# A change to a kernel

A Trainium2 kernel in raw Bass. Each change is traced through the code before it is run; then its result is given, and at the end why.

## The inputs

The reference program's inputs, by name, type and shape:

~~~text
x: float32 [64, 128, 256]
ctx_1024: float32 [64, 128, 256]
g_xattn: float32 [2]
g_ffn: float32 [2]
L0_xattn_W_qkv: float32 [256, 768]
L0_xattn_W_proj: float32 [256, 256]
L0_xattn_b_proj: float32 [256]
L0_ffn_router_w: float32 [8, 256]
L0_ffn_w1: float32 [8, 256, 1024]
L0_ffn_b1: float32 [8, 1024]
L0_ffn_w2: float32 [8, 1024, 256]
L0_ffn_b2: float32 [8, 256]
L1_xattn_wq: float32 [256, 256]
L1_xattn_wk: float32 [256, 256]
L1_xattn_wv: float32 [256, 256]
L1_xattn_wo: float32 [256, 256]
L1_ffn_gate_W: float32 [256, 4]
L1_ffn_gate_b: float32 [4]
L1_ffn_W1: float32 [4, 256, 256]
L1_ffn_b1: float32 [4, 256]
L1_ffn_g1: float32 [4, 256]
L1_ffn_be1: float32 [4, 256]
L1_ffn_W2: float32 [4, 256, 256]
L1_ffn_b2: float32 [4, 256]
L1_ffn_g2: float32 [4, 256]
L1_ffn_be2: float32 [4, 256]
~~~

## The kernel

This version passes the check below. Parts that the changes do not touch are left out, as marked.

~~~python
from contextlib import ExitStack
import concourse.bass as bass
from concourse import mybir
P = 128
ALU = mybir.AluOpType
ACT = mybir.ActivationFunctionType
AX_X = mybir.AxisListType.X
F32 = mybir.dt.float32
F32R = mybir.dt.float32r
BF16 = mybir.dt.bfloat16
I32 = mybir.dt.int32
U32 = mybir.dt.uint32
LN_EPS = 1e-5
class At:
    def __init__(self, pair, off, span=2):
        if isinstance(pair, int):
            pair, off = 0, span * pair + off
        self.pair, self.off, self.span = pair, off, span
    def __add__(self, n):
        return At(self.pair, self.off + n, self.span)
    def __sub__(self, n):
        return At(self.pair, self.off - n, self.span)
    @property
    def known(self):
        return isinstance(self.pair, int)
    @property
    def begun(self):
        return not self.known or self.off >= 0
    @property
    def at_edge(self):
        return self.known and self.off >= 0
    @property
    def parity(self):
        return self.off % 2
    def times(self, n, plus=0):
        return self.pair * (self.span * n) + (self.off * n + plus)
    def ring(self, count, n, plus=0):
        assert self.known or self.span % count == 0
        return self.pair * (self.span // count * n) + ((self.off // count) * n + plus)
    def within(self, count):
        return not self.known or 0 <= self.off < count
class Signal:
    def __init__(self, sem, per=1, base=0):
        self.sem, self.per, self.base = sem, per, base
    def after(self, batches):
        return Signal(self.sem, self.per, self.base + batches * self.per)
    def of(self, b):
        return self.sem
    def at(self, b, nth=None):
        return b.times(self.per, self.base + (self.per if nth is None else nth))
class Arrival:
    def __init__(self, sems, per=1, base=0):
        self.sems, self.per, self.base = sems, per, base
    def after(self, batches):
        return Arrival(self.sems, self.per, self.base + batches // len(self.sems) * 16 * self.per)
    def of(self, b):
        return self.sems[b.off % len(self.sems)]
    def at(self, b):
        return b.ring(len(self.sems), 16 * self.per, self.base + 16 * self.per)
def run_steps(eng, count, lead, tail, warm, step, span=2, start=None):
    if span is None:
        for s in range(-lead if start is None else start, count + tail):
            step(At(0, s, 8))
        return
    first = -(-warm // span) * span
    last = (count - lead) // span * span
    for s in range(-lead if start is None else start, first):
        step(At(0, s, span))
    with eng.Fori(first // span, last // span) as turn:
        for n in range(span):
            step(At(turn, n, span))
    for s in range(last, count + tail):
        step(At(0, s, span))
def flamingo_gated(nc, x, ctx_in, consts, gates, wq, wk, wv, wp, b_proj, router, w1_0, b1_0, w2_0, b2_0,
                   gate_w, gate_w_first, w1_1, w1_first_1, b2_1, g1_1, be1_1, w2_1, g2_1, be2_1, out):
    B, S, D = x.shape
    C = D // P
    H = 16
    DH = D // H
    N = B * S
    E0 = w1_0.shape[0]
    F0 = b1_0.shape[2] * P
    FC = F0 // P
    CAP = -(-3 * N // (2 * E0))
    G = 256
    GT = G // P
    BLOCKS = CAP // G
    NH = (N - E0) // G + E0
    OUT_BLOCKS = (E0 - 1) * BLOCKS + NH
    E1 = w1_1.shape[2]
    SOFT = float(DH) ** -0.5
    HP = 4
    FAR = float(1 << 20)
    assert S == P and C == 2 and DH == 16 and CAP % G == 0 and B % 8 == 0
    LEAD, TAIL, WARM, SPAN = 4, (13, 6), 16, 8
    CH = 4
    ATTENTION_WORDS = 18432
    QK_AT, PROB_AT = 7950, 12558
    PARTS = 4
    ZERO_PARTS = 12
    LAST_WEIGHTS, LAST_SPLIT = 2, 7
    F_AFTER = 67
    FIRST_WEIGHTS, FIRST_SPLIT, SPLIT_PARTS = 1, 5, 8
    assert E0 * CAP // P % ZERO_PARTS == 0
    es = ExitStack()
    with es:
        def sb(name, shape, dt=F32):
            return es.enter_context(nc.sbuf_tensor(name, shape, dt))
        def sem(name):
            return es.enter_context(nc.semaphore(name))
        def signal(name, per=1):
            return Signal(sem(name), per)
        def arrival(name, per=1, ring=2):
            return Arrival([sem(f"{name}_{n}") for n in range(ring)], per)
        x1_d = nc.dram_tensor("x1_d", (B, S, D), F32, kind="Internal").ap()
        x2_d = nc.dram_tensor("x2_d", (B, S, D), F32, kind="Internal").ap()
        x3_d = nc.dram_tensor("x3_d", (B, S, D), F32, kind="Internal").ap()
        slots_d = nc.dram_tensor("slots_d", (E0 * CAP, D), F32, kind="Internal").ap()
        eo_d = nc.dram_tensor("eo_d", (OUT_BLOCKS * G, D), F32, kind="Internal").ap()
        ps = es.enter_context(nc.psum_tensor("ps", [P, 8, 512], F32))
# ... lines 121 to 129 left out
        neg_half = cst[:, 276:277]
# ... lines 131 to 134 left out
        at = 288
# ... lines 136 to 144 left out
        pool_tick = sb("pool_tick", [1, 1])
        dve_tick = sb("dve_tick", [1, 1])
        v_aug = sb("v_aug", [P, 2, H, 32])
        nmax = sb("nmax", [P, 2, 4, 32])
        nmax_x = sb("nmax_x", [P, 2, 4, P], F32R)
        base = sb("base", [P, E0])
        onehot = sb("onehot", [P, CH + 1, E0], BF16)
        slot_all = sb("slot_all", [P, B], I32)
        wgt_all = sb("wgt_all", [P, B])
        w_q = sb("w_q", [P, C, D])
        w_k = sb("w_k", [P, C, D])
        w_vp = sb("w_vp", [P, C, D])
        wv_hi = sb("wv_hi", [P, C, D], F32R)
        wv_lo = sb("wv_lo", [P, C, D], F32R)
        wp_hi = sb("wp_hi", [P, C, D], F32R)
        wp_lo = sb("wp_lo", [P, C, D], F32R)
        bp_g = sb("bp_g", [P, D])
        w_r = sb("w_r", [P, C, E0])
        phase = es.enter_context(ExitStack())
        def psb(name, shape, dt=F32):
            return phase.enter_context(nc.sbuf_tensor(name, shape, dt))
        x_in = psb("x_in", [P, 8, D])
        c_t = psb("c_t", [P, 4, C, P])
        c_hi = psb("c_hi", [P, 2, C, P], F32R)
        c_lo = psb("c_lo", [P, 2, C, P], F32R)
        y_in = psb("y_in", [P, 4, D])
        slot_in = psb("slot_in", [P, 4, 1], I32)
        rows8 = psb("rows8", [P, 8, D])
        x2 = xh2 = rows8
        st1 = psb("st1", [P, 6])
        mv1 = psb("mv1", [P, 2])
        rs1 = psb("rs1", [P, 2])
        xh = psb("xh", [P, D])
        x_t = psb("x_t", [P, C, P])
        x2_t = psb("x2_t", [P, C, P])
        qk = psb("qk", [P, 4, 4, P])
# ... lines 181 to 187 left out
        o_t = psb("o_t", [P, 2, C, P])
        o_hi = psb("o_hi", [P, 2, C, P], F32R)
        o_lo = psb("o_lo", [P, 2, C, P], F32R)
        x1 = psb("x1", [P, 4, D])
        st2 = psb("st2", [P, 6])
        mv2 = psb("mv2", [P, 2])
        rs2 = psb("rs2", [P, 2])
# ... lines 195 to 216 left out
        hid_hi = psb("hid_hi", [P, FC, G], F32R)
# ... lines 218 to 281 left out
        fmv = psb("fmv", [P, 2])
        frs = psb("frs", [P, 4])
# ... lines 284 to 314 left out
        def signals(prefix, arrivals, counts):
            named = {name: arrival(prefix + name, per) for name, per in arrivals.items()}
            named.update({name: signal(prefix + name, per) for name, per in counts.items()})
            return named
# ... lines 319 to 353 left out
        def pick(t, b):
            if b.known:
                return t[b.off]
            v = t[bass.ds(b.times(1), 1)]
            return v.rearrange("a p n -> p (a n)") if len(t.shape) == 3 else v.rearrange("a p t n -> p (a t) n")
        def token(t, b, n=1):
            return t[:, b.off:b.off + n] if b.known else t[:, bass.ds(b.times(1), n)]
        def chunk(b):
            assert b.off % CH == 0 and b.span % CH == 0
            return At(b.pair, b.off // CH, b.span // CH)
        def row(t, b):
            if b.known:
                return t[b.off]
            return t[bass.ds(b.times(1), 1)].rearrange("a p n -> p (a n)")
        block = es.enter_context(nc.Block())
        @block.sync
        def _(sp):
# ... lines 371 to 376 left out
            def expert_at(g):
                return sp.value_load(expert_of[0:1, g.off:g.off + 1], min_val=0, max_val=E0 - 1) if g.off else 0
            def block_at(g):
                return sp.value_load(block_of[0:1, g.off:g.off + 1], min_val=0, max_val=E0 * BLOCKS - 1) if g.off else 0
            def out_at(g):
                return sp.value_load(out_of[0:1, g.off:g.off + 1], min_val=0, max_val=OUT_BLOCKS - 1) if g.off else 0
            def weights(g):
                if (g - 2).begun:
                    sp.wait_ge(z["wh_done"].of(g - 2), z["wh_done"].at(g - 2))
                    sp.wait_ge(z["wl_done"].of(g - 2), z["wl_done"].at(g - 2))
                e = bass.ds(expert_at(g), 1)
                raw = w_raws[g.parity]
                sp.dma_start(raw[:, 0:C * F0], w1_0[e].rearrange("e p c f -> p (e c f)")).then_inc(z["w_came"].of(g), 16)
                sp.dma_start(raw[:, C * F0:2 * C * F0], w2_0[e].rearrange("e p c f -> p (e c f)")).then_inc(z["w_came"].of(g), 16)
                if (g - 3).begun:
                    sp.wait_ge(z["eo_done"].of(g - 3), z["eo_done"].at(g - 3))
                sp.dma_start(b1_in[:, g.off % 3, :], b1_0[e].rearrange("e p c -> p (e c)")).then_inc(z["w_came"].of(g), 16)
                sp.dma_start(b2_in[:, g.off % 3, :], b2_0[e].rearrange("e p c -> p (e c)")).then_inc(z["w_came"].of(g), 16)
            def layer1_weights():
                sp.wait_ge(s_padded, 3)
                for dst, src in ((w1f, w1_1), (w2f, w2_1), (gw_in, gate_w), (gw_first, gate_w_first), (w1_first, w1_first_1), (b2_raw, b2_1), (g1_in, g1_1),
                                 (be1_in, be1_1), (g2_in, g2_1), (be2_in, be2_1)):
                    sp.dma_start(dst[0:E1] if dst is be2_in else dst[:], src).then_inc(s_fw, 16)
            def attention_weights(n):
                for dst, src in ((w_q, wq), (w_k, wk), (w_vp, wv)):
                    sp.dma_start(dst[:], src[n]).then_inc(s_w[n], 16)
            def fstep(s):
                b = s + 4
                if b.within(B):
                    if (b - 8).begun:
                        sp.wait_ge(f["summed"].of(b - 8), f["summed"].at(b - 8))
                    if s.known and s.off < B + TAIL[1] - F_AFTER:
                        sp.wait_ge(y1["x1_stored"].of(b), y1["x1_stored"].at(b))
                    sp.dma_start(x3[:, b.off % 8, :], row(x3_d, b)).then_inc(f["x3_came"].of(b), 16)
                b = s - 4
                if b.within(B):
                    sp.wait_ge(f["mix"].of(b), f["mix"].at(b))
                    sp.dma_start(row(out, b), x4[:, b.parity, :]).then_inc(f["x4_stored"].of(b), 16)
            for n in range(2):
# ... lines 416 to 459 left out
                if n == 0:
# ... lines 461 to 465 left out
                    def slots(g):
                        if (g - 3).begun:
                            sp.wait_ge(z["g_turned"].of(g - 3), z["g_turned"].at(g - 3))
                        sp.dma_start(xg[:, g.off % 3], slots_v[bass.ds(block_at(g), 1)].rearrange("g p t d -> p (g t) d"))\
                            .then_inc(z["xg_came"].of(g), 16)
# ... lines 471 to 473 left out
                    slots(At(0, 1))
                    sp.wait_ge(y["pr_done"].of(At(0, B - 1)), y["pr_done"].at(At(0, B - 1)))
                    weights(At(0, 1))
                    attention_weights(1)
                    for n_g in range(NH):
                        g = At(0, n_g)
                        if (g + 2).within(NH):
                            slots(g + 2)
                            weights(g + 2)
                        sp.wait_ge(z["eo_done"].of(g), z["eo_done"].at(g))
                        sp.dma_start(eo_v[bass.ds(out_at(g), 1)].rearrange("g p t d -> p (g t) d"), eo[:, g.parity])\
                            .then_inc(z["eo_stored"].of(g), 16)
                    for g in (NH - 2, NH - 1):
                        sp.wait_ge(z["eo_stored"].of(At(0, g)), z["eo_stored"].at(At(0, g)))
            run_steps(sp, B, 4, 5, 11, fstep, SPAN, start=B + TAIL[1] - F_AFTER)
            for b in (B - 2, B - 1):
                sp.wait_ge(f["x4_stored"].of(At(0, b)), f["x4_stored"].at(At(0, b)))
        @block.gpsimd
        def _(pool):
            def carrier():
                nc.gpsimd.tensor_tensor(pool_tick[:], neg_half[0:1], neg_half[0:1], ALU.mult)
            pool.memset(ones_bf[:], 1.0).then_inc(s_set, 1)
            pool.memset(base[:], 0.0).then_inc(s_set, 1)
            pool.memset(v_aug[:], 0.0).then_inc(s_vz, 1)
            pool.wait_ge(s_vz, 1)
            pool.memset(v_aug[:, :, :, DH:DH + 1], 1.0).then_inc(s_set, 1)
            def fstep(s):
                b = s - 2
                if b.within(B):
                    st = f["k_rstd"]
                    pool.wait_ge(f["k_stats"].of(b), f["k_stats"].at(b))
                    if (b - 1).begun:
                        pool.wait_ge(f["u_scaled"].of(b - 1), f["u_scaled"].at(b - 1))
                    nc.gpsimd.tensor_tensor(k_rs[:, 1, :], k_mv[:, :, 1], neg_half.to_broadcast([P, E1]), ALU.pow).then_inc(st.sem, 1)
                    pool.wait_ge(f["gwt_done"].of(b), f["gwt_done"].at(b))
                    pool.wait_ge(st.of(b), st.at(b, 1))
                    nc.gpsimd.tensor_tensor(k_rw[:], k_rs[:, 1, :], gw8[:, b.parity, 0:E1], ALU.mult).then_inc(st.sem, 1)
                b = s + 1
                if b.within(B):
                    st = f["rstd"]
                    pool.wait_ge(f["st"].of(b), f["st"].at(b))
                    if (b - 1).begun:
                        pool.wait_ge(f["xf_done"].of(b - 1), f["xf_done"].at(b - 1))
                    nc.gpsimd.tensor_tensor(frs[:, 1:2], fmv[:, 1:2], neg_half, ALU.pow).then_inc(st.sem, 1)
                    pool.wait_ge(st.of(b), st.at(b, 1))
                    nc.gpsimd.tensor_tensor(frs[:, 3:4], fmv[:, 0:1], frs[:, 1:2], ALU.mult).then_inc(st.sem, 1)
                b = s - 1
                if b.within(B):
                    pool.wait_ge(f["gate_mix"].of(b), f["gate_mix"].at(b))
                    if (b - 2).begun:
                        pool.wait_ge(f["gw_turned"].of(b - 2), f["gw_turned"].at(b - 2))
                    nc.gpsimd.tensor_tensor(gw8[:, b.parity, 0:E1], gwa[:], gwb[:], ALU.add).then_inc(f["gwt_done"].sem, 1)
                b = s
                if b.within(B):
                    st = f["h_rstd"]
                    pool.wait_ge(f["h_stats"].of(b), f["h_stats"].at(b))
                    if (b - 1).begun:
                        pool.wait_ge(f["z_act"].of(b - 1), f["z_act"].at(b - 1))
                    nc.gpsimd.tensor_tensor(h_rs[:, 1, :], h_mv[:, :, 1], neg_half.to_broadcast([P, E1]), ALU.pow).then_inc(st.sem, 1)
                b = s - 2
                if b.within(B):
                    pool.wait_ge(f["u_scaled"].of(b), f["u_scaled"].at(b))
                    if (b - 1).begun:
                        pool.wait_ge(f["summed"].of(b - 1), f["summed"].at(b - 1))
                    nc.gpsimd.tensor_tensor(u2s[:], u2g[:, b.parity, 0:2, :], u2g[:, b.parity, 2:4, :], ALU.add).then_inc(f["halved"].sem, 1)
                b = s - 2
                if b.within(B):
                    pool.wait_ge(f["halved"].of(b), f["halved"].at(b))
                    nc.gpsimd.tensor_tensor(u2t[:], u2s[:, 0, :], u2s[:, 1, :], ALU.add).then_inc(f["summed"].sem, 1)
                    pool.wait_ge(f["summed"].of(b), f["summed"].at(b, 1))
                    nc.gpsimd.tensor_tensor(rest[:, b.parity, :], u2t[:], x3[:, b.off % 8, :], ALU.add).then_inc(f["summed"].sem, 1)
                b = s - 3
                if b.within(B):
                    pool.wait_ge(f["summed"].of(b), f["summed"].at(b))
                    pool.wait_ge(f["mixed_done"].of(b), f["mixed_done"].at(b))
                    if (b - 2).begun:
                        pool.wait_ge(f["x4_stored"].of(b - 2), f["x4_stored"].at(b - 2))
                    nc.gpsimd.tensor_tensor(x4[:, b.parity, :], rest[:, b.parity, :], mixed[:, b.parity, :], ALU.add).then_inc(f["mix"].sem, 1)
            for n in range(2):
                y = sy[n]
                def masked(dst, src):
                    return nc.gpsimd.tensor_tensor(dst, src.unsqueeze(2).to_broadcast([P, 2, 2, P]),
                                                   head_mask.unsqueeze(1).unsqueeze(3).to_broadcast([P, 2, 2, P]), ALU.mult)
                def rstd(stats, mv, rs, steps, b):
                    pool.wait_ge(stats.of(b), stats.at(b))
                    if (b - 1).begun:
                        pool.wait_ge(steps.of(b - 1), steps.at(b - 1))
                    nc.gpsimd.tensor_tensor(rs[:, 0:1], mv[:, 1:2], eps, ALU.add).then_inc(steps.sem, 1)
                    pool.wait_ge(steps.of(b), steps.at(b, 1))
                    nc.gpsimd.tensor_tensor(rs[:, 1:2], rs[:, 0:1], neg_half, ALU.pow).then_inc(steps.sem, 1)
                def step(s):
                    b = s + 1
                    if b.within(B):
                        if (b - 1).begun:
                            pool.wait_ge(y["xh_done"].of(b - 1), y["xh_done"].at(b - 1))
                        rstd(y["n1_stats"], mv1, rs1, y["n1_rstd"], b)
                    b = s - 5
                    if n == 0 and b.within(B):
                        if (b - 1).begun:
                            pool.wait_ge(y["xh2_done"].of(b - 1), y["xh2_done"].at(b - 1))
                        rstd(y["n2_stats"], mv2, rs2, y["n2_rstd"], b)
                    b = s + 4
                    if n == 1 and b.within(B):
                        if (b - 4).begun:
                            pool.wait_ge(y["x2_done"].of(b - 4), y["x2_done"].at(b - 4))
                        nc.gpsimd.tensor_copy(slot_in[:, b.off % 4, :], token(slot_all, b)).then_inc(y["slot_read"].sem, 1)
                        pool.wait_ge(y["slot_read"].of(b), y["slot_read"].at(b))
                        if not b.known:
                            carrier()
                        pool.indirect_dma_start(
                            out=y_in[:, b.off % 4, :], out_offset=None, in_=eo_d[0:E0 * CAP, :],
                            in_offset=bass.IndirectOffsetOnAxis(ap=slot_in[:, b.off % 4, 0:1], axis=0),
                            bounds_check=E0 * CAP - 1, oob_is_err=False).then_inc(y["y_came"].of(b), 16)
                    b = s - 1
                    if n == 0 and b.within(B):
                        pool.wait_ge(y["xh_done"].of(b), y["xh_done"].at(b))
                        if b.known and b.off == 0:
                            pool.wait_ge(s_bias, 1)
                        nc.gpsimd.tensor_tensor(x_in[:, b.off % 8, :], x_in[:, b.off % 8, :], bp_g[:], ALU.add)\
                            .then_inc(y["res_biased"].sem, 1)
                    b = s - 4
                    if b.within(B):
                        pool.wait_ge(y["o_t_done"].of(b), y["o_t_done"].at(b))
                        if (b - 2).begun:
                            pool.wait_ge(y["pr_done"].of(b - 2), y["pr_done"].at(b - 2))
                        nc.gpsimd.tensor_tensor(o_lo[:, b.parity], o_t[:, b.parity], o_hi[:, b.parity], ALU.subtract)\
                            .then_inc(y["o_lo_done"].sem, 1)
                    b = s
                    if b.within(B):
                        if (b - 2).begun:
                            pool.wait_ge(y["s1_done"].of(b - 2), y["s1_done"].at(b - 2))
                        pool.wait_ge(y["qk_out"].of(b), y["qk_out"].at(b, 1))
                        masked(km_r[:, b.parity], qk[:, b.off % 4, 2:4, :]).then_inc(y["km_done"].sem, 1)
                        if (b - 2).begun:
                            pool.wait_ge(y["s2_done"].of(b - 2), y["s2_done"].at(b - 2))
                        masked(qm[:, b.parity], qk[:, b.off % 4, 0:2, :]).then_inc(y["qm_done"].sem, 1)
# ... lines 610 to 625 left out
                            out=slots_d, out_offset=bass.IndirectOffsetOnAxis(ap=slot_s[:, chunk(b - j).parity, j:j + 1], axis=0),
                            in_=xh2[:, b.off % 8, :], in_offset=None,
                            bounds_check=E0 * CAP - 1, oob_is_err=False).then_inc(y["scattered"].of(b), 16)
                    if n == 1 and s.known and s.off >= F_AFTER - 4:
                        fstep(At(0, s.off - F_AFTER))
                run_steps(pool, B, LEAD, TAIL[n], WARM, step, None)
                if n == 0:
                    for b in range(B - 8, B):
                        pool.wait_ge(y["scattered"].of(At(0, b)), y["scattered"].at(At(0, b)))
                    for g in (NH - 2, NH - 1):
                        pool.wait_ge(z["eo_stored"].of(At(0, g)), z["eo_stored"].at(At(0, g)))
            run_steps(pool, B, 4, 4, 11, fstep, SPAN, start=B + TAIL[1] - F_AFTER)
        @block.scalar
        def _(act):
            act.wait_ge(s_cst, 48)
            nc.scalar.activation(g_t[:], g_in[:], ACT.Tanh).then_inc(s_tanh, 1)
            act.wait_ge(s_tanh, 1)
            act.wait_ge(s_bp, 16)
            nc.scalar.activation(bp_g[:], bp_g[:], ACT.Copy, scale=g_t[:, 0:1]).then_inc(s_bias, 1)
            def fstep(s):
                b = s + 1
                if b.within(B):
                    act.wait_ge(f["rstd"].of(b), f["rstd"].at(b))
                    if (b - 8).begun:
                        act.wait_ge(f["mixed_done"].of(b - 8), f["mixed_done"].at(b - 8))
                    nc.scalar.activation(xf[:, b.off % 8, 0:D], x3[:, b.off % 8, :], ACT.Identity, scale=frs[:, 1:2], bias=frs[:, 3:4])\
                        .then_inc(f["xf_done"].sem, 1)
                    act.wait_ge(f["x_turned"].of(b), f["x_turned"].at(b))
                    if (b - 2).begun:
                        act.wait_ge(f["gates_done"].of(b - 2), f["gates_done"].at(b - 2))
                    nc.scalar.activation(xft_hi[:, b.parity].rearrange("p c k -> p (c k)"), ps[:, 0, 0:D], ACT.Copy)\
                        .then_inc(f["x_hi_done"].sem, 1)
                b = s - 2
                if b.within(B):
                    act.wait_ge(f["u_done"].of(b), f["u_done"].at(b))
                    act.wait_ge(f["k_rstd"].of(b), f["k_rstd"].at(b))
                    for e in range(E1):
                        nc.scalar.activation(u2g[:, b.parity, e, :], u2g[:, b.parity, e, :], ACT.Copy, scale=k_rw[:, e:e + 1])\
                            .then_inc(f["u_scaled"].sem, 1)
                b = s
                if b.within(B):
                    act.wait_ge(f["h_rstd"].of(b), f["h_rstd"].at(b))
                    if (b - 2).begun:
                        act.wait_ge(f["z_turned"].of(b - 2), f["z_turned"].at(b - 2))
                    for e in range(E1):
                        nc.scalar.activation(z1[:, b.parity, e, :], ps[:, 2 + e // 2, (e % 2) * D:(e % 2 + 1) * D], ACT.Copy,
                                             scale=h_rs[:, 1, e:e + 1]).then_inc(f["z_act"].sem, 1)
                    act.wait_ge(f["gate_steps"].of(b), f["gate_steps"].at(b))
                    if (b - 1).begun:
                        act.wait_ge(f["gate_mix"].of(b - 1), f["gate_mix"].at(b - 1))
                    nc.scalar.activation(gexp[:], gdiff[:], ACT.Exp).then_inc(f["gexp_done"].sem, 1)
                b = s - 2
                if b.within(B):
                    act.wait_ge(f["gw_turned"].of(b), f["gw_turned"].at(b))
                    if (b - 2).begun:
                        act.wait_ge(f["be_done"].of(b - 2), f["be_done"].at(b - 2))
                    nc.scalar.activation(gw8_t[0:E1, b.parity, :], ps[0:E1, 1, 0:P], ACT.Copy).then_inc(f["gw_t_done"].sem, 1)
                b = s
                if b.within(B):
                    if (b - 2).begun:
                        act.wait_ge(f["down1_done"].of(b - 2), f["down1_done"].at(b - 2))
                    for e in range(E1):
                        if e % 2 == 0:
                            act.wait_ge(f["z_turned"].of(b), f["z_turned"].at(b, e // 2 + 1))
                        for c in range(C):
                            nc.scalar.activation(a_t[:, b.parity, e, c, :], ps[:, 4 + e // 2, (e % 2 * 2 + c) * P:(e % 2 * 2 + c + 1) * P],
                                                 ACT.Relu, scale=g1_in[:, e, c:c + 1], bias=be1_in[:, e, c:c + 1])\
                                .then_inc(f["a_done"].sem, 1)
            for n in range(2):
# ... lines 695 to 697 left out
                def step(s):
# ... lines 699 to 713 left out
                    if b.within(B):
                        act.wait_ge(y["o2_done"].of(b), y["o2_done"].at(b))
                        if (b - 2).begun:
                            act.wait_ge(y["o_lo_done"].of(b - 2), y["o_lo_done"].at(b - 2))
                        if (b - 2).begun:
                            act.wait_ge(y["pr_done"].of(b - 2), y["pr_done"].at(b - 2))
                        nc.scalar.activation(o_t[:, b.parity].rearrange("p a k -> p (a k)"), b4[:, 0:D], ACT.Copy).then_inc(y["o_t_done"].sem, 1)
                        nc.scalar.activation(o_hi[:, b.parity].rearrange("p a k -> p (a k)"), b4[:, 0:D], ACT.Copy).then_inc(y["o_t_done"].sem, 1)
                    b = s - 3
                    if b.within(B):
# ... lines 724 to 797 left out
                    def split_weights(g):
                        act.wait_ge(z["w_came"].of(g), z["w_came"].at(g))
                        if (g - 2).begun:
                            act.wait_ge(z["down_done"].of(g - 2), z["down_done"].at(g - 2))
                        for k in range(PARTS):
                            cols = slice(k * 4096 // PARTS, (k + 1) * 4096 // PARTS)
                            nc.scalar.activation(w_hl[:, g.parity, 0, cols], w_raws[g.parity][:, cols], ACT.Copy).then_inc(z["wh_done"].sem, 1)
                    def turned(g):
                        for c in range(C):
                            act.wait_ge(z["g_turned"].of(g), z["g_turned"].at(g, c + 1))
                            if c == 0:
                                if (g - 2).begun:
                                    act.wait_ge(z["up_done"].of(g - 2), z["up_done"].at(g - 2))
                            nc.scalar.activation(xgt_hi[:, g.parity, c, :], ps[:, 6 + c, 0:G], ACT.Copy)\
                                .then_inc(z["xg_hi_done"].sem, 1)
# ... lines 813 to 990 left out
                    def projections(w, part, src):
                        for m in range(C):
                            for c in range(C):
                                mm = pe.matmul(b5[:, (part + m) * P:(part + m + 1) * P], w[:, c, m * P:(m + 1) * P],
                                               src[:, c, :], start=(c == 0), stop=(c == C - 1))
                        return mm
# ... lines 997 to 1070 left out
                        mm.then_inc(y["pr_done"].sem, 1)
# ... lines 1072 to 1092 left out
                    def turn(g):
                        pe.wait_ge(z["xg_came"].of(g), z["xg_came"].at(g))
                        if (g - 1).begun:
                            pe.wait_ge(z["xg_lo_done"].of(g - 1), z["xg_lo_done"].at(g - 1))
                        for c in range(C):
                            for t in range(GT):
                                mm = pe.transpose(ps[:, 6 + c, t * P:(t + 1) * P], xg[:, g.off % 3, t, c * P:(c + 1) * P], ident)
                            mm.then_inc(z["g_turned"].sem, 1)
# ... lines 1101 to 1136 left out
        def _(dve):
            def carrier():
                dve.memset(dve_tick[:], 0.0)
# ... lines 1140 to 1148 left out
            def stats(banks, st, sig, done, b, half):
                dve.wait_ge(done.of(b), done.at(b, half + 1))
                for e in (2 * half, 2 * half + 1):
                    nc.vector.bn_stats(st[:, e, :], ps[:, banks + half, (e % 2) * D:(e % 2 + 1) * D]).then_inc(sig.sem, 1)
            def stats_in_all(st, mv, sig, b):
                dve.wait_ge(sig.of(b), sig.at(b, E1))
                if not b.known:
                    carrier()
                for e in range(E1):
                    nc.vector.bn_aggr(mv[:, e, :], st[:, e, :]).then_inc(sig.sem, 1)
                dve.wait_ge(sig.of(b), sig.at(b, 2 * E1))
                nc.vector.tensor_scalar(mv[:, :, 1], mv[:, :, 1], eps, None, ALU.add).then_inc(sig.sem, 1)
            def out_of_psum(b, half):
                if (b - 2).begun:
                    dve.wait_ge(f["halved"].of(b - 2), f["halved"].at(b - 2))
                two = slice(2 * half, 2 * half + 2)
                nc.vector.tensor_tensor(u2g[:, b.parity, two, :].rearrange("p e n -> p (e n)"), ps[:, 6 + half, :],
                                        g2_in[:, two, :].rearrange("p e n -> p (e n)"), ALU.mult).then_inc(f["u_done"].sem, 1)
            def fstep(s):
# ... lines 1168 to 1193 left out
                if b.within(B):
# ... lines 1195 to 1197 left out
                    nc.vector.scalar_tensor_tensor(out=mixed[:, b.parity, :], in0=xf[:, b.off % 8, 0:D], scalar=g_t[:, 3:4],
                                                   in1=ps[:, 1, 256:512], op0=ALU.mult, op1=ALU.add).then_inc(f["mixed_done"].sem, 1)
                b = s
                if b.within(B):
# ... lines 1202 to 1212 left out
                    if (b - 1).begun:
                        dve.wait_ge(f["gexp_done"].of(b - 1), f["gexp_done"].at(b - 1))
                    nc.vector.tensor_scalar(gdiff[:], gtop[:, 1:2], gtop[:, 0:1], None, ALU.subtract).then_inc(gs.sem, 1)
                b = s + 1
                if b.within(B):
                    dve.wait_ge(f["x_hi_done"].of(b), f["x_hi_done"].at(b))
                    nc.vector.tensor_tensor(xft_lo[:, b.parity].rearrange("p c k -> p (c k)"), ps[:, 0, 0:D],
                                            xft_hi[:, b.parity].rearrange("p c k -> p (c k)"), ALU.subtract).then_inc(f["x_lo_done"].sem, 1)
                b = s - 1
                if b.within(B):
# ... lines 1223 to 1225 left out
                if b.within(B):
                    dve.wait_ge(f["x3_came"].of(b), f["x3_came"].at(b))
                    if (b - 1).begun:
                        dve.wait_ge(f["rstd"].of(b - 1), f["rstd"].at(b - 1))
                    nc.vector.bn_stats(fst[:], x3[:, b.off % 8, :]).then_inc(f["st"].sem, 1)
                    dve.wait_ge(f["st"].of(b), f["st"].at(b, 1))
                    if not b.known:
                        carrier()
                    nc.vector.bn_aggr(fmv[:], fst[:]).then_inc(f["st"].sem, 1)
                    dve.wait_ge(f["st"].of(b), f["st"].at(b, 2))
                    nc.vector.tensor_scalar(fmv[:, 1:2], fmv[:, 1:2], eps, None, ALU.add).then_inc(f["st"].sem, 1)
                    nc.vector.tensor_scalar(fmv[:, 0:1], fmv[:, 0:1], -1.0, None, ALU.mult).then_inc(f["st"].sem, 1)
                b = s - 1
                if b.within(B):
# ... lines 1240 to 1244 left out
            for n in range(2):
                y = sy[n]
                dve.wait_ge(s_wv[n], 1)
                nc.vector.tensor_tensor(wv_lo[:], w_vp[:], wv_hi[:], ALU.subtract).then_inc(s_wv[n], 1)
                def step(s):
                    b = s - 1
# ... lines 1251 to 1265 left out
                    if n == 0 and b.within(B):
                        dve.wait_ge(y["n2_rstd"].of(b), y["n2_rstd"].at(b))
                        if (b - 8).begun:
                            dve.wait_ge(y["scattered"].of(b - 8), y["scattered"].at(b - 8))
                        nc.vector.tensor_scalar(xh2[:, b.off % 8, :], x1[:, b.off % 4, :], mv2[:, 0:1], rs2[:, 1:2], ALU.subtract, ALU.mult)\
                            .then_inc(y["xh2_done"].sem, 1)
                    b = s - 1
                    if b.within(B):
                        dve.wait_ge(y["max_turned"].of(b), y["max_turned"].at(b))
                        if (b - 2).begun:
                            dve.wait_ge(y["s2_done"].of(b - 2), y["s2_done"].at(b - 2))
                        nc.vector.tensor_tensor(nmax_x[:, b.parity], b7[:, 0:P].unsqueeze(1).to_broadcast([P, 4, P]),
                                                row_mask.unsqueeze(2).to_broadcast([P, 4, P]), ALU.mult).then_inc(y["nmax_done"].sem, 1)
                    b = s - 12
                    if n == 0 and b.off % CH == 0 and b.within(B):
                        c = chunk(b)
                        st = y["slots_steps"]
                        dve.wait_ge(st.of(c), st.at(c, 2))
                        nc.vector.tensor_scalar(kept[:], pos[:], float(CAP), None, ALU.is_le).then_inc(st.sem, 1)
                        nc.vector.tensor_scalar(posc[:], pos[:], float(CAP), -1.0, ALU.min, ALU.add).then_inc(st.sem, 1)
                        dve.wait_ge(st.of(c), st.at(c, 4))
                        nc.vector.reciprocal(p8[:], den8[:]).then_inc(st.sem, 1)
                        dve.wait_ge(st.of(c), st.at(c, 6))
                        nc.vector.tensor_scalar(far[:], kept[:], -FAR, FAR, ALU.mult, ALU.add).then_inc(st.sem, 1)
                        nc.vector.tensor_tensor(slot_f[:], ecap[:], posc[:], ALU.add).then_inc(st.sem, 1)
                        dve.wait_ge(st.of(c), st.at(c, 7))
                        nc.vector.scalar_tensor_tensor(out=token(wgt_all, b, CH), in0=p8[:], scalar=g_t[:, 2:3], in1=kept[:],
                                                       op0=ALU.mult, op1=ALU.mult).then_inc(st.sem, 1)
                        dve.wait_ge(st.of(c), st.at(c, 9))
                        nc.vector.tensor_copy(token(slot_all, b, CH), slot_f[:]).then_inc(st.sem, 1)
                        nc.vector.tensor_tensor(slot_s[:, c.parity, :], slot_f[:], far[:], ALU.add).then_inc(st.sem, 1)
                        dve.wait_ge(st.of(c), st.at(c, 12))
                    b = s - 11
                    if n == 0 and b.off % CH == 0 and b.within(B):
                        c = chunk(b)
                        st = y["slots_steps"]
                        dve.wait_ge(y["cum_read"].of(c), y["cum_read"].at(c))
                        nc.vector.tensor_tensor(cumsel[:], cum[:], onehot[:, 0:CH, :], ALU.mult).then_inc(st.sem, 1)
                        dve.wait_ge(st.of(c), st.at(c, 1))
                        nc.vector.tensor_reduce(pos[:], cumsel[:], AX_X, ALU.add).then_inc(st.sem, 1)
                        nc.vector.tensor_scalar(ecap[:], first[:], -float(CAP), float(E0 * CAP), ALU.mult, ALU.add).then_inc(st.sem, 1)
                        dve.wait_ge(y["ex_done"].of(c), y["ex_done"].at(c))
                        nc.vector.tensor_reduce(den8[:], ex8[:], AX_X, ALU.add).then_inc(st.sem, 1)
                    b = s + 2
                    if b.within(B):
                        dve.wait_ge(y["x_came"].of(b), y["x_came"].at(b))
                        src = x_in
                        if n == 1:
                            src = x2
                            dve.wait_ge(y["x2_done"].of(b), y["x2_done"].at(b))
                        nc.vector.bn_stats(st1[:], src[:, b.off % 8, :]).then_inc(y["n1_stats"].sem, 1)
                        dve.wait_ge(y["n1_stats"].of(b), y["n1_stats"].at(b, 1))
                        if not b.known:
# ... lines 1319 to 1330 left out
                    if n == 0 and (s - 4).within(B):
                        dve.wait_ge(y["pr_done"].of(s - 4), y["pr_done"].at(s - 4))
                    b = s - 10
                    if n == 0 and b.off % CH == 0 and b.within(B):
# ... lines 1335 to 1347 left out
                    if b.within(B):
                        dve.wait_ge(y["pr_done"].of(b), y["pr_done"].at(b))
                        if n == 0:
                            dve.wait_ge(y["res_biased"].of(b), y["res_biased"].at(b))
# ... lines 1352 to 1356 left out
                    if n == 1 and b.within(B):
                        dve.wait_ge(y["x_came"].of(b), y["x_came"].at(b))
                        dve.wait_ge(y["y_came"].of(b), y["y_came"].at(b))
                        nc.vector.scalar_tensor_tensor(out=x2[:, b.off % 8, :], in0=y_in[:, b.off % 4, :], scalar=token(wgt_all, b),
                                                       in1=x_in[:, b.off % 8, :], op0=ALU.mult, op1=ALU.add).then_inc(y["x2_done"].sem, 1)
                    b = s - 4
                    if n == 0 and b.within(B):
                        dve.wait_ge(y["x1_done"].of(b), y["x1_done"].at(b))
                        nc.vector.bn_stats(st2[:], x1[:, b.off % 4, :]).then_inc(y["n2_stats"].sem, 1)
                        dve.wait_ge(y["n2_stats"].of(b), y["n2_stats"].at(b, 1))
                        if not b.known:
                            carrier()
                        nc.vector.bn_aggr(mv2[:], st2[:]).then_inc(y["n2_stats"].sem, 1)
                    b = s - 9
                    if n == 0 and b.off % CH == 0 and b.within(B):
# ... lines 1372 to 1376 left out
                        if (c - 1).begun:
                            dve.wait_ge(y["ex_done"].of(c - 1), y["ex_done"].at(c - 1))
                        nc.vector.tensor_tensor(diff[:], lg[:], top[:].unsqueeze(2).to_broadcast([P, CH, E0]), ALU.subtract).then_inc(st.sem, 1)
                        dve.wait_ge(st.of(c), st.at(c, 2))
                        nc.vector.scalar_tensor_tensor(out=firsts[:], in0=diff[:], scalar=0.0,
                                                       in1=rev_e.unsqueeze(1).to_broadcast([P, CH, E0]),
                                                       op0=ALU.is_ge, op1=ALU.mult).then_inc(st.sem, 1)
                        dve.wait_ge(st.of(c), st.at(c, 3))
                        nc.vector.tensor_reduce(first[:], firsts[:], AX_X, ALU.max).then_inc(st.sem, 1)
# ... lines 1386 to 1498 left out
                    def split_weights(g):
                        if (g - 2).begun:
                            dve.wait_ge(z["down_done"].of(g - 2), z["down_done"].at(g - 2))
                        for k in range(PARTS):
                            cols = slice(k * 4096 // PARTS, (k + 1) * 4096 // PARTS)
                            dve.wait_ge(z["wh_done"].of(g), z["wh_done"].at(g, k + 1))
                            nc.vector.tensor_tensor(w_hl[:, g.parity, 1, cols], w_raws[g.parity][:, cols], w_hl[:, g.parity, 0, cols],
                                                    ALU.subtract).then_inc(z["wl_done"].sem, 1)
                    def turned(g):
                        for c in range(C):
                            dve.wait_ge(z["xg_hi_done"].of(g), z["xg_hi_done"].at(g, c + 1))
                            if c == 0:
                                if (g - 2).begun:
                                    dve.wait_ge(z["up_done"].of(g - 2), z["up_done"].at(g - 2))
                            nc.vector.tensor_tensor(xgt_lo[:, g.parity, c, :], ps[:, 6 + c, 0:G], xgt_hi[:, g.parity, c, :],
                                                    ALU.subtract).then_inc(z["xg_lo_done"].sem, 1)
# ... lines 1515 to 1564 left out
def _lay_out(i):
    import numpy as np
    B = i["x"].shape[0]
    a = {k: np.asarray(v) for k, v in i.items()}
    def rows(w):
        return w.reshape(-1, 128, w.shape[-1]).transpose(1, 0, 2)
    def by_score_order(w):
        return w.reshape(2, 4, 2, 16, -1).transpose(1, 0, 2, 3, 4).reshape(w.shape)
    def rows_then(w, last):
        return np.concatenate([w[1:], last[None, :]])
    def first_rows(w):
        return np.concatenate([np.broadcast_to(w[0:1], (255, w.shape[1])), np.zeros((1, w.shape[1]), w.dtype)])
# ... lines 1577 to 1603 left out
def kernel(**inputs):
# ... lines 1605 to 1610 left out
    for name, a in _lay_out(inputs).items():
        arrays[f"in_{name}_dram"] = a
        args[name] = nc.dram_tensor(f"in_{name}_dram", a.shape, _mybir.dt.from_np(a.dtype), kind="ExternalInput").ap()
    shape = _np.asarray(inputs["x"]).shape
    out = nc.dram_tensor("out_0_dram", shape, _mybir.dt.float32, kind="ExternalOutput").ap()
# ... lines 1616 to 1619 left out
~~~

## The check

Each version is built for the chip and then run in the instruction-level simulator with its race detector on. The run must end, and the outputs must be finite and agree with the reference within bounds. A version can fail by a data race, a semaphore race, a deadlock, NaN or inf, wrong values, a read of memory that it has not written, or a refusal by the build. The simulator fills memory that was never written with NaN and refuses most reads of bytes that still belong to an earlier tile.

## Change 1, to the kernel above

~~~diff
--- before.py
+++ after.py
@@ -95,7 +95,7 @@
     LEAD, TAIL, WARM, SPAN = 4, (13, 6), 16, 8
     CH = 4
     ATTENTION_WORDS = 18432
-    QK_AT, PROB_AT = 7950, 12558
+    QK_AT, PROB_AT = 7946, 12554
     PARTS = 4
     ZERO_PARTS = 12
     LAST_WEIGHTS, LAST_SPLIT = 2, 7
@@ -151,6 +151,7 @@
         onehot = sb("onehot", [P, CH + 1, E0], BF16)
         slot_all = sb("slot_all", [P, B], I32)
         wgt_all = sb("wgt_all", [P, B])
+        slot_in = sb("slot_in", [P, 4, 1], I32)
         w_q = sb("w_q", [P, C, D])
         w_k = sb("w_k", [P, C, D])
         w_vp = sb("w_vp", [P, C, D])
@@ -168,7 +169,6 @@
         c_hi = psb("c_hi", [P, 2, C, P], F32R)
         c_lo = psb("c_lo", [P, 2, C, P], F32R)
         y_in = psb("y_in", [P, 4, D])
-        slot_in = psb("slot_in", [P, 4, 1], I32)
         rows8 = psb("rows8", [P, 8, D])
         x2 = xh2 = rows8
         st1 = psb("st1", [P, 6])
@@ -483,8 +483,6 @@
                         sp.wait_ge(z["eo_done"].of(g), z["eo_done"].at(g))
                         sp.dma_start(eo_v[bass.ds(out_at(g), 1)].rearrange("g p t d -> p (g t) d"), eo[:, g.parity])\
                             .then_inc(z["eo_stored"].of(g), 16)
-                    for g in (NH - 2, NH - 1):
-                        sp.wait_ge(z["eo_stored"].of(At(0, g)), z["eo_stored"].at(At(0, g)))
             run_steps(sp, B, 4, 5, 11, fstep, SPAN, start=B + TAIL[1] - F_AFTER)
             for b in (B - 2, B - 1):
                 sp.wait_ge(f["x4_stored"].of(At(0, b)), f["x4_stored"].at(At(0, b)))
@@ -498,6 +496,15 @@
             pool.wait_ge(s_vz, 1)
             pool.memset(v_aug[:, :, :, DH:DH + 1], 1.0).then_inc(s_set, 1)
             def fstep(s):
+                b = s + 1
+                if b.within(B):
+                    st = f["rstd"]
+                    pool.wait_ge(f["st"].of(b), f["st"].at(b))
+                    if (b - 1).begun:
+                        pool.wait_ge(f["xf_done"].of(b - 1), f["xf_done"].at(b - 1))
+                    nc.gpsimd.tensor_tensor(frs[:, 1:2], fmv[:, 1:2], neg_half, ALU.pow).then_inc(st.sem, 1)
+                    pool.wait_ge(st.of(b), st.at(b, 1))
+                    nc.gpsimd.tensor_tensor(frs[:, 3:4], fmv[:, 0:1], frs[:, 1:2], ALU.mult).then_inc(st.sem, 1)
                 b = s - 2
                 if b.within(B):
                     st = f["k_rstd"]
@@ -508,15 +515,6 @@
                     pool.wait_ge(f["gwt_done"].of(b), f["gwt_done"].at(b))
                     pool.wait_ge(st.of(b), st.at(b, 1))
                     nc.gpsimd.tensor_tensor(k_rw[:], k_rs[:, 1, :], gw8[:, b.parity, 0:E1], ALU.mult).then_inc(st.sem, 1)
-                b = s + 1
-                if b.within(B):
-                    st = f["rstd"]
-                    pool.wait_ge(f["st"].of(b), f["st"].at(b))
-                    if (b - 1).begun:
-                        pool.wait_ge(f["xf_done"].of(b - 1), f["xf_done"].at(b - 1))
-                    nc.gpsimd.tensor_tensor(frs[:, 1:2], fmv[:, 1:2], neg_half, ALU.pow).then_inc(st.sem, 1)
-                    pool.wait_ge(st.of(b), st.at(b, 1))
-                    nc.gpsimd.tensor_tensor(frs[:, 3:4], fmv[:, 0:1], frs[:, 1:2], ALU.mult).then_inc(st.sem, 1)
                 b = s - 1
                 if b.within(B):
                     pool.wait_ge(f["gate_mix"].of(b), f["gate_mix"].at(b))
@@ -567,17 +565,34 @@
                         if (b - 1).begun:
                             pool.wait_ge(y["xh_done"].of(b - 1), y["xh_done"].at(b - 1))
                         rstd(y["n1_stats"], mv1, rs1, y["n1_rstd"], b)
-                    b = s - 5
-                    if n == 0 and b.within(B):
-                        if (b - 1).begun:
-                            pool.wait_ge(y["xh2_done"].of(b - 1), y["xh2_done"].at(b - 1))
-                        rstd(y["n2_stats"], mv2, rs2, y["n2_rstd"], b)
+                    def second_rstd():
+                        b = s - 5
+                        if n == 0 and b.within(B):
+                            if (b - 1).begun:
+                                pool.wait_ge(y["xh2_done"].of(b - 1), y["xh2_done"].at(b - 1))
+                            rstd(y["n2_stats"], mv2, rs2, y["n2_rstd"], b)
+                    def low_part():
+                        b = s - 4
+                        if b.within(B):
+                            pool.wait_ge(y["o_t_done"].of(b), y["o_t_done"].at(b))
+                            if (b - 2).begun:
+                                pool.wait_ge(y["pr_done"].of(b - 2), y["pr_done"].at(b - 2))
+                            nc.gpsimd.tensor_tensor(o_lo[:, b.parity], o_t[:, b.parity], o_hi[:, b.parity], ALU.subtract)\
+                                .then_inc(y["o_lo_done"].sem, 1)
+                    if (s - 4).within(B) and not (s - 3).within(B):
+                        low_part()
+                        second_rstd()
+                    else:
+                        second_rstd()
                     b = s + 4
                     if n == 1 and b.within(B):
                         if (b - 4).begun:
                             pool.wait_ge(y["x2_done"].of(b - 4), y["x2_done"].at(b - 4))
                         nc.gpsimd.tensor_copy(slot_in[:, b.off % 4, :], token(slot_all, b)).then_inc(y["slot_read"].sem, 1)
                         pool.wait_ge(y["slot_read"].of(b), y["slot_read"].at(b))
+                        if b.off == 0:
+                            for g in (NH - 2, NH - 1):
+                                pool.wait_ge(z["eo_stored"].of(At(0, g)), z["eo_stored"].at(At(0, g)))
                         if not b.known:
                             carrier()
                         pool.indirect_dma_start(
@@ -591,13 +606,8 @@
                             pool.wait_ge(s_bias, 1)
                         nc.gpsimd.tensor_tensor(x_in[:, b.off % 8, :], x_in[:, b.off % 8, :], bp_g[:], ALU.add)\
                             .then_inc(y["res_biased"].sem, 1)
-                    b = s - 4
-                    if b.within(B):
-                        pool.wait_ge(y["o_t_done"].of(b), y["o_t_done"].at(b))
-                        if (b - 2).begun:
-                            pool.wait_ge(y["pr_done"].of(b - 2), y["pr_done"].at(b - 2))
-                        nc.gpsimd.tensor_tensor(o_lo[:, b.parity], o_t[:, b.parity], o_hi[:, b.parity], ALU.subtract)\
-                            .then_inc(y["o_lo_done"].sem, 1)
+                    if not ((s - 4).within(B) and not (s - 3).within(B)):
+                        low_part()
                     b = s
                     if b.within(B):
                         if (b - 2).begun:
@@ -632,8 +642,6 @@
                 if n == 0:
                     for b in range(B - 8, B):
                         pool.wait_ge(y["scattered"].of(At(0, b)), y["scattered"].at(At(0, b)))
-                    for g in (NH - 2, NH - 1):
-                        pool.wait_ge(z["eo_stored"].of(At(0, g)), z["eo_stored"].at(At(0, g)))
             run_steps(pool, B, 4, 4, 11, fstep, SPAN, start=B + TAIL[1] - F_AFTER)
         @block.scalar
         def _(act):
@@ -1276,8 +1284,7 @@
                             dve.wait_ge(y["s2_done"].of(b - 2), y["s2_done"].at(b - 2))
                         nc.vector.tensor_tensor(nmax_x[:, b.parity], b7[:, 0:P].unsqueeze(1).to_broadcast([P, 4, P]),
                                                 row_mask.unsqueeze(2).to_broadcast([P, 4, P]), ALU.mult).then_inc(y["nmax_done"].sem, 1)
-                    b = s - 12
-                    if n == 0 and b.off % CH == 0 and b.within(B):
+                    def slots_from_places(b):
                         c = chunk(b)
                         st = y["slots_steps"]
                         dve.wait_ge(st.of(c), st.at(c, 2))
@@ -1295,6 +1302,9 @@
                         nc.vector.tensor_copy(token(slot_all, b, CH), slot_f[:]).then_inc(st.sem, 1)
                         nc.vector.tensor_tensor(slot_s[:, c.parity, :], slot_f[:], far[:], ALU.add).then_inc(st.sem, 1)
                         dve.wait_ge(st.of(c), st.at(c, 12))
+                    b = s - 12
+                    if n == 0 and b.off % CH == 0 and b.within(B) and b.off != B - 2 * CH:
+                        slots_from_places(b)
                     b = s - 11
                     if n == 0 and b.off % CH == 0 and b.within(B):
                         c = chunk(b)
@@ -1306,6 +1316,8 @@
                         nc.vector.tensor_scalar(ecap[:], first[:], -float(CAP), float(E0 * CAP), ALU.mult, ALU.add).then_inc(st.sem, 1)
                         dve.wait_ge(y["ex_done"].of(c), y["ex_done"].at(c))
                         nc.vector.tensor_reduce(den8[:], ex8[:], AX_X, ALU.add).then_inc(st.sem, 1)
+                        if b.off == B - 2 * CH:
+                            slots_from_places(b)
                     b = s + 2
                     if b.within(B):
                         dve.wait_ge(y["x_came"].of(b), y["x_came"].at(b))
~~~

### Trace

1. Hunks in order.
 - `QK_AT, PROB_AT`: 7950→7946 and 12558→12554.
 - `slot_in` [P,4,1] I32 (16 bytes per partition) moves from `psb` to `sb`.
 - SP drops its two `eo_stored` waits after the expert loop.
 - Pool `fstep`: the `rstd` block (b=s+1) now precedes the `k_rstd` block (b=s-2).
 - Pool `step`: `second_rstd` and `low_part` become functions. They swap places on one step.
 - Pool `step`: the `eo_stored` waits go behind the slot copy at `b.off == 0`.
 - Pool drops those waits at the end of n=0.
 - DVE: `slots_from_places` for the chunk at B-8 runs in the s-11 block instead of the s-12 block.

2. Do the new offsets match the layout? Words before `qk` in the phase, old version:
 - x_in 2048, c_t 1024 (3072), c_hi 512 (3584), c_lo 512 (4096), y_in 1024 (5120), slot_in 4 (5124), rows8 2048 (7172).
 - st1 6 (7178), mv1 2 (7180), rs1 2 (7182), xh 256 (7438), x_t 256 (7694), x2_t 256 (7950).
 
 That is exactly 7950, the old constant. Without `slot_in` it is 7946, the new constant. The gap PROB_AT - QK_AT stays 4608. The phase base rises by as much as the offset of `qk` in the phase falls, so `qk` keeps its absolute address. All sizes are whole 4-byte words, so element alignment holds. The total grows by no more than a few dozen bytes if the phase is padded to `ATTENTION_WORDS`; the full total cannot be formed.

3. Who writes `slot_in` before it is read? `tensor_copy(slot_in[...], token(slot_all, b))` on Pool increments `slot_read`, and Pool waits for it before the indirect DMA. Reuse at b-4 waits for `x2_done(b-4)`, which follows `y_came(b-4)`, so that DMA has read its indices. The copy at b=0 can now run while the experts run. It lands in persistent memory, which no expert tensor shares.

4. Is `slot_all` complete at that early copy? DVE increments in `slots_steps` per chunk: cumsel 1, pos 2, ecap 3, den8 4, kept 5, posc 6, p8 7, far 8, slot_f 9, wgt_all 10, slot_all 11, slot_s 12. Pool still waits for `scattered` of B-8..B-1 before n=1. Each scatter reads `slot_s`, the twelfth write. The Pool wait on the step count is left out, but a scatter using `slot_s` needs step 12, after the eleventh on DVE's in-order queue.

5. Does the gather see stored expert rows? At n=1 the Pool starts at s=-4, so b=s+4=0, and waits for `eo_stored` of NH-2 and NH-1 before `indirect_dma_start`. Pool uses `run_steps(..., None)`, so every s is known and `b.off == 0` holds exactly once, before all later gathers. Earlier blocks of that step are idle: s+1=-3, and s-5 is out of range. The DRAM order on `eo_d` is intact. The two-semaphore ring is covered by the two last groups.

6. What else did SP's removed waits order? They ordered the last two stores' reads of `eo[:, g.parity]` before SP's n=1 loads. SP still waits for `eo_done(NH-1)`, so expert compute is finished, but the store DMA may be in flight. The Trainium skill's DMA page says the same queue does not order two DMAs. The question is whether `eo` shares bytes with anything n=1 writes before the gather.
 - `y_in` (words 4096..5119) is written by the gather, behind the wait.
 - `rows8` (5120..7167 now) is written by `x2`, which waits for `y_came`; `xh` and `x_t` follow it.
 - x_in and c_t (0..3071) can be written earlier.
 
 The placement of `eo` is in the omitted allocations. No printed line puts it in that range, and none excludes it. This stays an open risk.

7. Does the Pool `fstep` swap create a cycle? `rstd(s+1)` needs `st(s+1)` and `xf_done(s)`. DVE does the x3 statistics after its x_lo block for b=s+1, which needs `x_hi_done(s+1)`, hence `xf_done(s+1)`, hence `rstd(s+1)`. So the statistics must be at least s+2 there, and `st(s+1)` comes from DVE step s-1. `xf_done(s)` is the first ACT item of its step s-1, after ACT step s-2, which needs k_rstd(s-4) and h_rstd(s-2). Pool finished k_rstd(s-3) and h_rstd(s-1) in its step s-1. For s=20: rstd(21) needs neither k_rstd(18) nor gwt_done(18). The two blocks share no buffer that either of them writes, and each semaphore keeps its own order.

8. When does the Pool order change in `step`? `(s - 4).within(B) and not (s - 3).within(B)` holds only at s=B+3. For s=3, s-4=-1 fails. There `low_part` handles B-1 before `second_rstd` handles B-2. On all other steps the trailing call runs, so each b is done once. At n=1 `second_rstd` is empty. Each function sets its own `b`; the next block sets `b = s + 4`.

9. Can that swap deadlock at n=0? `low_part(B-1)` needs `o_t_done(B-1)` and `pr_done(B-3)`. It now blocks n2_rstd(B-2), which `xh2(B-2)` needs. A cycle needs the attention of B-1 to sit behind xh2(B-2) on DVE, or behind its transpose on PE or ACT. Printed DVE order at step s: xh2, then `nmax` for s-1, later pr_done(s-4). `nmax(B-1)` belongs to step B, well before B+3. `pr_done(B-1)` and x1 of B-1 come after `low_part` anyway. n2_stats(B-2) is DVE step B+2 and needs pr_done(B-2), already enabled by Pool's o_lo at step B+2. The normalisation of the attention output is left out; no printed line closes a cycle.

10. Does the moved DVE chunk work fire once? B-8 passes s-11 at s=B+3 and s-12 at s=B+4. Any turn would end no later than B, so both are known. Inside a turn b.off is at most 7-12=-5, never equal to B-8. At s=B+4 the exclusion skips it; at s=B+3 the call runs, after den8. Chunk B-4 is untouched. The next chunk's work begins at B+5.

11. Are its operands ready at B+3? The internal waits 2, 4, 6, 7, 9, 12 cover pos, den8, posc, p8 with kept, slot_f and the writes. `slot_s[:, c.parity]` was last used by rows B-16..B-13. DVE's xh2 block waited for `scattered(b - 8)` on earlier steps: even if xh2 is at s-6, B+3 has passed scattered(B-11). Those index reads are complete. No cross-engine wait is added, so this cannot block DVE.

12. Weighing. Offsets, slot lifetime, DRAM order, DVE counts and the `fstep` order close. The riskiest new access is the n=1 loads beside the last `eo` stores, then the step B+3 swap. For the gather itself the closing line is the `eo_stored` wait at `b.off == 0`. No printed line yields a certain fault, so the forecast is a pass, with a data race as the main alternative.

Verdict before the run: it passes the check (chance of passing: 70 in 100).

### Result

The version passed the check. It also gave the right result on a Trainium2 chip.

## Why change 1 passed

A near version failed with a data race:

~~~text
RaceCondition: Single-core race (core 0)
WRITE(hid_hi) without proper synchronization with prior op WRITE(slot_in) which is Pool instruction #650, but this WRITE is only synchronized with Pool instructions through #641.
Prior Instruction I-5191 :  PL TensorCopy wait:S[scattered_7]>=128 out=[dt.int32@slot_in_set:[[4, 128], [1, 1]]] in=[dt.int32@slot_all_set:[[64, 128], [1, 1]]]  update:S[slot_read]++1
Current Instruction I-35054 : DVE TensorCopy wait:S[z_hid_done]>=3 out=[dt.float32r@hid_hi_set+512:[[2048, 128], [1, 256]]] in=[dt.float32@hid_set+512:[[1024, 128], [1, 256]]]  update:S[z_hid_hi_done]++1
~~~

From that version to this one:

~~~diff
--- before.py
+++ after.py
@@ -96,5 +96,5 @@
     CH = 4
     ATTENTION_WORDS = 18432
-    QK_AT, PROB_AT = 7950, 12558
+    QK_AT, PROB_AT = 7946, 12554
     PARTS = 4
     ZERO_PARTS = 12
@@ -152,4 +152,5 @@
         slot_all = sb("slot_all", [P, B], I32)
         wgt_all = sb("wgt_all", [P, B])
+        slot_in = sb("slot_in", [P, 4, 1], I32)
         w_q = sb("w_q", [P, C, D])
         w_k = sb("w_k", [P, C, D])
@@ -169,5 +170,4 @@
         c_lo = psb("c_lo", [P, 2, C, P], F32R)
         y_in = psb("y_in", [P, 4, D])
-        slot_in = psb("slot_in", [P, 4, 1], I32)
         rows8 = psb("rows8", [P, 8, D])
         x2 = xh2 = rows8
~~~

The weakest place is the first slot copy of the second layer. The `eo_stored` waits now stand after `nc.gpsimd.tensor_copy(slot_in[:, b.off % 4, :], token(slot_all, b))`, so Pool can write `slot_in` while the experts still run. Before the copy, Pool has only waited for the scatters.

`slot_in = sb("slot_in", [P, 4, 1], I32)` keeps this right: the bytes belong to no phase, so no expert tensor reuses them.

The near version still had `slot_in = psb("slot_in", [P, 4, 1], I32)`. Its message shows Pool's TensorCopy I-5191, after only `scattered_7>=128`, writing `slot_in`. DVE's TensorCopy I-35054 writes `hid_hi`, another `psb` tensor, and is synchronized with Pool only through #641, not #650. The two writes are reported as conflicting, so they share bytes. Nothing orders them.

The deciding rule comes from the message: two writes to shared bytes on different engines need an order between them. The Trainium skill's architecture page likewise calls unsynchronized concurrent access to the same memory a real hazard. In the kernel before the change, Pool's `eo_stored` waits at the end of the first layer came before the copy and protected the same `psb` placement.

The trace in hindsight. The forecast was right. Step 3 decided it: the copy at b=0 can run during the experts and "lands in persistent memory, which no expert tensor shares". Recounted, steps 4, 8, 10 and 11 hold, and so do the sums in step 2: 7950 falls to 7946, and the moved chunk runs once, at B+3. One figure in step 10 is wrong: inside a turn `b.off` would be at most 7-12=-5 only in the s-12 block, and in the s-11 block, where the new call stands, it would reach 7-11=-4. That is still never B-8, so the conclusion holds. Step 6 left `eo` against the early loads open, and step 9 left the attention normalisation open; both rested on left-out lines, as did part of step 7, which inferred the place of the x3 statistics. The pass settles these doubts for the simulator. The chip run gave the right result but does not prove an order. Step 12 named the second layer's loads beside the last `eo` stores as the riskiest new access, then the swap at step B+3, and did not name the slot copy, which is where the near version failed.

To carry over. When a wait is moved behind a write that it used to precede, check whether the written buffer shares bytes with tensors of the phase that may still be running. If it does, look for another wait that orders the write, or for storage that outlives both phases.
